# A change to a kernel

A Trainium2 kernel in raw Bass. Each change is traced through the code before it is run; then its result is given, and at the end why.

## The inputs

From the reference program:

~~~python
kernel_name = 'mk_decoder_preln_d1_seqx_r4_7b4e37'
~~~

The reference program's inputs, by name, type and shape:

~~~text
x: float32 [2, 512, 1024]
ctx_4096: float32 [2, 1024, 1024]
L0_attn_Wq: float32 [1024, 4096]
L0_attn_Wk: float32 [1024, 1024]
L0_attn_Wv: float32 [1024, 1024]
L0_attn_Wo: float32 [4096, 1024]
L0_xattn_x1_scale: float32 [1]
L0_xattn_x1_zp: float32 [1]
L0_xattn_x2_scale: float32 [1]
L0_xattn_x2_zp: float32 [1]
L0_ffn_A_w: float32 [512, 1024]
L0_ffn_B_w: float32 [1024, 512]
L0_ffn_Wq_w: float32 [16, 1024]
L0_ffn_keys: float32 [64, 16]
~~~

## The kernel

This version passes the check below. Parts that the changes do not touch are left out, as marked.

~~~python
from contextlib import ExitStack
import numpy as np
import concourse.bass as bass
from concourse import mybir
BACC = {"dynamic_dma_scratch_size": 2048}
P = 128
ALU = mybir.AluOpType
ACT = mybir.ActivationFunctionType
F32 = mybir.dt.float32
F32R = mybir.dt.float32r
BF16 = mybir.dt.bfloat16
HEAD = 128
GROUPS = 8
HPG = 4
ROPE_THETA = 10000.0
EPS = 1e-5
EXPERTS, RANK, TOP_K, ROUTER = 64, 8, 16, 16
# ... lines 18 to 20 left out
NEVER = -3.0e38
# ... lines 22 to 24 left out
XI = {p: n for n, p in enumerate(PROD)}
PANELS, TURNED = 4, 2
# ... lines 27 to 30 left out
QUARTER = {"A00": 0, "A10": 1, "A01": 2, "A11": 3}
# ... lines 32 to 37 left out
TILES = 8 * PANELS
SCORE_AT = {3: (0, 0), 2: (1, 0), 1: (2, 0), 0: (1, 384)}
# ... lines 40 to 43 left out
CHUNKS = ((0, (0,)), (512, (1, 3)), (1024, (2,)))
CHUNK_WIDTH = (512, 512, 256)
UNITS = 64
HALVES = 16
SEQ = ("P1", "P6", "P2", "P7", "P5", "P4", "P3")
NARROW_HEADS = ([("q", h) for h in range(4, 16, 2)] + [("k", 4)] + [("q", h) for h in range(16, 26, 2)] + [("k", 6)]
                + [("q", h) for h in range(26, 32, 2)])
NARROW = len(NARROW_HEADS)
JOBS = 7 * NARROW
PLACES = [(1, 1)] + [(u, p) for u in range(2, UNITS)
                     for p in ((0, 1, 2) if u in (4, 8, 12, 16) else (0,) if u == 52 else (0, 1))]
# ... lines 55 to 68 stand in the diff
    KT = D // P
    TT = NB * S // P
    TPB = TT // NB
    H = S
# ... lines 73 to 75 left out
    def hold(es, mark=""):
        def sb(name, shape, dt):
            return es.enter_context(nc.sbuf_tensor(name, shape, dt))
        def sem(name):
            return es.enter_context(nc.semaphore(mark + name))
        return sb, sem
    with ExitStack() as whole:
        sb, _ = hold(whole)
# ... lines 84 to 94 left out
        banks = whole.enter_context(nc.psum_tensor("banks", [P, 8, 512], F32))
        qk_dram = nc.dram_tensor("qk_dram", [GROUPS * (HPG + 1), NB, P, H], F32, kind="Internal").ap()
# ... lines 97 to 99 left out
        with ExitStack() as first:
            sb1, _ = hold(first)
            resid = sb1("resid", [P, TT, D], F32)
            raw = sb1("raw", [P, 2, D], F32)
            proj = (sb1("xc", [P, 7, 2, KT // 2, H], F32R), sb1("wraw", [P, 2, 4, D], F32),
                    sb1("wring", [P, 2, 3, D], F32R), sb1("ta", [P, D], F32),
                    sb1("cos", [P, H], F32), sb1("sin", [P, H], F32))
        with ExitStack() as second:
            sb2, _ = hold(second)
            kv_raw = sb2("kv_raw", [P, 2, H], F32)
            q_raw = sb2("q_raw", [P, 2, H], F32)
            q_first = sb2("q_hi", [P, 2, H], F32R)
            q_made = sb2("q_made", [P, 2, H], F32)
# ... lines 113 to 125 stand in the diff
            n_turn = sb2("n_turn", [P, 2, H], F32)
            lo_a = sb2("nring_lo_a", [P, 2, H], F32R)
            lo_b = sb2("nring_lo_b", [P, 2, H], F32R)
            n_ta = sb2("n_ta", [P, H], F32)
            n_p1 = sb2("n_p1", [P, H], F32)
            sb2("tables_kept", [P, 2 * H], F32)
# ... lines 132 to 138 stand in the diff
            sb3("raw_kept", [P, 2 * D], F32)
            w00 = sb3("w00", [P, 2 * PAIRS, H], F32)
            w11 = sb3("w11", [P, 2 * PAIRS, H], F32)
            w10 = sb3("w10", [P, 2 * PAIRS, H], F32)
            w01 = sb3("w01", [P, 2 * PAIRS, H], F32)
# ... lines 144 to 148 left out
        with ExitStack() as es:
            sb4, _ = hold(es)
# ... lines 151 to 187 left out
def row_scale_in(nc, moments, lnw, ts, var_ready):
    nc.vector.tensor_scalar(lnw[:, 0, ts], moments[:, ts, 1], EPS, None, ALU.add).then_inc(var_ready, 1)
def row_scale_out(nc, lnw, rstd, ts, link):
    link(nc.vector.reciprocal(lnw[:, 2, ts], lnw[:, 1, ts]))
    link(nc.vector.tensor_tensor(lnw[:, 3, ts], lnw[:, 0, ts], lnw[:, 2, ts], ALU.mult))
    link(nc.vector.tensor_tensor(lnw[:, 2, ts], lnw[:, 3, ts], lnw[:, 1, ts], ALU.add))
    link(nc.vector.tensor_scalar(lnw[:, 3, ts], lnw[:, 2, ts], 0.5, None, ALU.mult))
    link(nc.vector.reciprocal(rstd[:, ts], lnw[:, 3, ts]))
def attention(nc, held, es, x_t, Wq, Wk, Wv, Wo, cos_in, sin_in, quant_in, ctx_rows, qk_dram, v_dram, o_dram,
              A_w, B_w, proj, heads, narrow, outp, resid, ident, identb, stats, moments, rstd, lnw, mean_rstd, scal,
              calc, scl, one, raw, a_rows, b_rows, q2, banks, KT, TT, TPB, H):
    _, sem = held
    SCALE = float(HEAD) ** -0.5
    D = KT * P
# ... lines 202 to 208 stand in the diff
    turned = banks[:, 3:5, :]
    mixed = banks[:, 5, :]
# ... lines 211 to 226 left out
    st = [sem(f"stored{n}") for n in range(4)]
    kv_in, q_in = sem("kv_in"), [sem(f"q_in{n}") for n in range(2)]
    kv_hi, kv_lo, q_hi, q_lo = sem("kv_hi"), sem("kv_lo"), sem("q_hi"), sem("q_lo")
    score_done, masked_done, exp_done = sem("score_done"), sem("masked_done"), sem("exp_done")
    inv_done, prob_done, wide_done = sem("inv_done"), sem("prob_done"), sem("wide_done")
# ... lines 232 to 238 stand in the diff
    s_added = {n: sem(f"added_{n}") for n in ("S1", "S2", "S3", "S4")}
    w00_in, w10_in, w11_in, w01_in = ([sem(f"w{n}_in{q}") for q in range(2)] for n in ("00", "10", "11", "01"))
    o_in = [sem(f"o_in{n}") for n in range(2)]
# ... lines 242 to 248 stand in the diff
    def alpha(s, fb):
        return banks[:, (6 if s % 2 and s != LASTP else 0) + fb, :]
# ... lines 251 to 254 left out
    def product_bank(s, p, fb):
        if p in ("P1", "P2"):
            return alpha(s, fb)
        return gamma(s, fb) if p in ("P5", "P3") else beta(fb)
# ... lines 259 to 289 left out
    def batch_of(u):
        return (u % 8) // 4
    def jobs_of(u):
        return [JOB_AT[u, p] for p in (0, 1, 2) if (u, p) in JOB_AT]
# ... lines 294 to 301 stand in the diff
        return banks[:, 6 + j % 2, :]
# ... lines 303 to 314 stand in the diff
    def o_names(u):
# ... lines 316 to 321 stand in the diff
        return banks[:, 4 * (m % 2) + 2 * tp:4 * (m % 2) + 2 * tp + 2, :]
    def w01_pair(q):
        return w01[:, 2 * q:2 * q + 2, :]
    def w_pair(m, q):
        return {"P2": w10, "P3": w11, "P6": w11, "P7": w00, "P4": w10}[OUT[m]][:, 2 * q:2 * q + 2, :]
    def out_factor(m, q):
        return w01_pair(q) if OUT[m] == "P5" else w_pair(m, q)
    STEPS = PAIRS * len(OUT)
    block = es.enter_context(nc.Block())
    @block.sync
    def _(sp):
        def load_w(s, names):
            W, col = (Wk, 0) if s == 0 else (Wq, 0) if s < TURNED else (Wv, s - TURNED)
            for name in names:
                f0 = col * 512 + int(name[1]) * 256
                k0 = int(name[2]) * 512
                sp.dma_start(quarter(s, name).rearrange("p (k c) -> p k c", k=KH),
                             W[k0:k0 + 512, f0:f0 + 256].rearrange("(k p) c -> p k c", p=P)
                             ).then_inc(w_in[s % 2][QUARTER[name]], 16)
        def store(s, c, fb):
# ... lines 342 to 344 left out
            if s < TURNED:
                head = (GROUPS if s else 0) + 2 * i + fb
                sp.dma_start(qk_dram[head, j], qst[slot_of(n)]).then_inc(st[slot_of(n)], 16)
            else:
                f0 = (s - TURNED) * 512 + i * 256
                sp.dma_start(v_dram[j * H + fb * 256:j * H + fb * 256 + 256, f0:f0 + 256]
                             .rearrange("(a p) c -> p a c", p=P),
                             qst[slot_of(n)].rearrange("p (a c) -> p a c", c=256)).then_inc(st[slot_of(n)], 16)
        def load_kv(h):
            g, b = h // 2, h % 2
# ... lines 355 to 362 stand in the diff
                         ).then_inc(kv_in, 16)
        def load_q(u):
# ... lines 365 to 393 stand in the diff
                sp.dma_start(o_dram[name][o_place(u)[1]], o_st[u % 2][:]).then_inc(o_kept[u % 2], 16)
        def load_wo(part, head, half, arrived, q):
            k0 = (head + 2 * q) * HEAD
            sp.dma_start(part[:, 2 * q:2 * q + 2, :],
                         Wo[k0:k0 + 2 * HEAD, half * 512:half * 512 + 512]
                         .rearrange("(k p) c -> p k c", p=P)).then_inc(arrived[q // 4], 16)
        def load_wo_early(n):
            which, q = n // PAIRS, n % PAIRS
            if n % PAIRS == 0:
                sp.wait_ge(job_done, JOBS - (4, 1, 3, 0)[which])
            if which == 0:
                load_wo(w00, 0, 0, w00_in, q)
            elif which == 1:
                load_wo(w10, 2 * PAIRS, 0, w10_in, q)
            elif which == 2:
                load_wo(w11, 2 * PAIRS, 1, w11_in, q)
            else:
                load_wo(w01, 0, 1, w01_in, q)
# ... lines 412 to 436 left out
        def load_ctx(n):
            if n >= 2:
                sp.wait_ge(c_quant, n - 1)
            sp.dma_start(raw[:, n % 2, :], ctx_rows[n * P:(n + 1) * P, :]).then_inc(ctx_in[n % 2], 16)
# ... lines 441 to 452 left out
        for s, c in BLOCKS:
            if (s, c) == (LASTP, "C10"):
                sp.wait_ge(p_done, done(LASTP, "P2", 1))
                for n in range(4):
                    sp.wait_ge(st[n], 16 * (TILES - 8) // 4)
# ... lines 458 to 464 left out
            if s + 2 < PANELS and c == "C10":
                sp.wait_ge(w_lo, AT[s, "P5"])
                load_w(s + 2, ("A11",))
                sp.wait_ge(w_lo, AT[s, "P3"])
                load_w(s + 2, ("A10",))
            if s + 2 < PANELS and c == "C11":
                sp.wait_ge(w_lo, AT[s, "P3"] + 1)
                load_w(s + 2, ("A00", "A01"))
            if (s, c) == (LASTP, "C10"):
                sp.wait_ge(w_lo, len(ORDER))
                load_narrow(0)
                load_narrow(1)
        early = 0
        for u in range(1, UNITS):
            if u + 2 < UNITS:
                load_q(u + 2)
            if u % 4 == 1 and half_of(u) + 1 < HALVES:
                load_kv(half_of(u) + 1)
            if (u - 1, 0) in JOB_AT:
                keep_turned(JOB_AT[u - 1, 0])
            if u >= 2:
                keep_out(u - 2)
            for j in jobs_of(u):
                if j % 7 == 6 and j // 7 + 2 < NARROW:
                    load_narrow(j // 7 + 2)
            for p in (1, 2):
                if (u - 1, p) in JOB_AT:
                    keep_turned(JOB_AT[u - 1, p])
# ... lines 493 to 522 stand in the diff
                m = 2 * (n - 4)
                sp.dma_start(b_rows[:, m:m + 2, :], B_w[m * P:(m + 2) * P, :].rearrange("(n p) c -> p n c", p=P)
# ... lines 525 to 527 left out
    def _(pool):
# ... lines 529 to 543 left out
        def weight_sum(s, name):
            use = 16 * (s // 2 + 1)
# ... lines 546 to 548 left out
                nc.gpsimd.tensor_tensor(ta[:], quarter(s, "A10"), quarter(s, "A11"), ALU.add).then_inc(w_sum, 1)
            elif name == "S3":
                nc.gpsimd.tensor_tensor(quarter(s, "A10"), quarter(s, "A00"), quarter(s, "A10"),
                                        ALU.subtract).then_inc(w_sum, 1)
            elif name == "S2":
                pool.wait_ge(w_sum, 4 * s + SUMS["S3"])
                nc.gpsimd.tensor_tensor(quarter(s, "A00"), ta[:], quarter(s, "A00"), ALU.subtract).then_inc(w_sum, 1)
            else:
                pool.wait_ge(w_sum, 4 * s + SUMS["S2"])
                nc.gpsimd.tensor_tensor(quarter(s, "A01"), quarter(s, "A01"), quarter(s, "A00"),
                                        ALU.subtract).then_inc(w_sum, 1)
        def turn_sum(n):
            t = n % TPB
            if n < TPB:
                pool.wait_ge(t3_sum, t + 1)
                nc.gpsimd.tensor_tensor(right(t, 0), right(t, 0), left(t, 0), ALU.subtract).then_inc(t_sum, 1)
            elif n < 2 * TPB:
                pool.wait_ge(t_sum, t + 1)
                nc.gpsimd.tensor_tensor(left(t, 0), right(t, 1), left(t, 0), ALU.add).then_inc(t_sum, 1)
            else:
                pool.wait_ge(t_sum, TPB + t + 1)
                pool.wait_ge(fill_turned, TPB + t + 1)
                nc.gpsimd.tensor_tensor(left(t, 1), left(t, 1), left(t, 0), ALU.subtract).then_inc(t_sum, 1)
        def k_low(h):
            pool.wait_ge(kv_hi, 2 * h + 1)
            nc.gpsimd.tensor_tensor(kT[1][:, h % 2, :], kv_raw[:, 0, :], as32(kT[0][:, h % 2, :]),
                                    ALU.subtract).then_inc(kv_lo, 1)
        def v_low(h):
            pool.wait_ge(kv_hi, 2 * h + 2)
            nc.gpsimd.tensor_tensor(vv[1][:, h % 2, :, :], kv_raw[:, 1, :].rearrange("p (j c) -> p j c", c=HEAD),
                                    as32(vv[0][:, h % 2, :, :]), ALU.subtract).then_inc(kv_lo, 1)
        def q_low(u):
            pool.wait_ge(q_hi, u + 1)
            nc.gpsimd.tensor_tensor(qh[1][:, u % 2, :], q_raw[:, u % 2, :], as32(qh[0][:, u % 2, :]),
# ... lines 583 to 621 stand in the diff
                pool.wait_ge(s_added[name], 16 * before)
            nc.gpsimd.dma_start(out=o_dram[name][k:k + 4].rearrange("k p c -> (k p) c"),
                                in_=o_dram[source][k:k + 4].rearrange("k p c -> (k p) c"),
                                accum_op=ALU.add, max_dma_last_dim=8192).then_inc(s_added[name], 16)
# ... lines 626 to 699 left out
    def _(act):
# ... lines 701 to 705 left out
        def ln_scale(t):
            act.wait_ge(scaled_mean, 1 if t < TPB else 2)
            nc.scalar.activation(resid[:, t, :], resid[:, t, :], ACT.Identity, bias=mean_rstd[:, t:t + 1],
                                 scale=rstd[:, t:t + 1]).then_inc(ln_out_a, 1)
# ... lines 710 to 721 left out
        def keep_p1(s):
            for fb in range(2):
                act.wait_ge(p_done, done(s, "P1", fb))
                nc.scalar.copy(p1_copy(s, fb), alpha(s, fb)).then_inc(p1_read, 1)
        def k_high(h):
            act.wait_ge(kv_in, 32 * h + 32)
            nc.scalar.copy(kT[0][:, h % 2, :], kv_raw[:, 0, :]).then_inc(kv_hi, 1)
# ... lines 729 to 731 left out
        def q_high(u):
# ... lines 733 to 735 left out
            nc.scalar.copy(qh[0][:, u % 2, :], q_raw[:, u % 2, :]).then_inc(q_hi, 1)
        def narrow_high(j):
            e, p = j // 7, SEQ[j % 7]
            if j < 2:
                act.wait_ge(p_done, done(LASTP, "P4", 1))
            elif j < 4:
                act.wait_ge(p_done, done(LASTP, "P5", 1))
# ... lines 743 to 752 stand in the diff
                nc.scalar.copy(n_p1[:], job_bank(j)).then_inc(job_p1, 1)
        def first_high(f):
            q = f % PAIRS
# ... lines 756 to 762 stand in the diff
            act.wait_ge(w00_in[q // 4], 64)
            nc.scalar.copy(ob[0][:, f % 2, :, :], w00[:, 2 * q:2 * q + 2, :]).then_inc(fb_hi, 1)
        def keep_first(f):
            if f % PAIRS == PAIRS - 1:
                act.wait_ge(first_done, f + 1)
                for n in range(2):
                    nc.scalar.copy(p1[:, 2 * (f // PAIRS) + n, :], banks[:, 6 + n, :]).then_inc(first_read, 1)
        def step_high(s):
            m, q = s // PAIRS, s % PAIRS
# ... lines 772 to 774 left out
            else:
                act.wait_ge(step_done, s - 1)
            nc.scalar.copy(oa[0][:, s % 2, :, :], oraw[:, s % 2, :, :]).then_inc(oa_hi, 1)
            if m == 0:
# ... lines 779 to 786 stand in the diff
                act.wait_ge(turn_done, 3 * u + c + 1)
                if c == 0 and u > 0:
                    act.wait_ge(mix_done, u)
                nc.scalar.copy(pT[0][:, CHUNKS[c][0]:CHUNKS[c][0] + CHUNK_WIDTH[c]],
                               turned_chunk(turned, mixed, c)).then_inc(pT_hi, 1)
        def exps(u):
# ... lines 793 to 800 stand in the diff
            nc.scalar.activation(prob[:, 0:512], prob[:, 0:512], ACT.Identity, scale=inv[:, 3:4]).then_inc(wide_done, 1)
        def keep_out(u):
# ... lines 803 to 805 left out
            nc.scalar.activation(o_st[u % 2][:], mixed[:], ACT.Identity,
                                 scale=-1.0 if batch_of(u) else 1.0).then_inc(o_copied, 1)
        def scale_ctx(n):
            act.wait_ge(ctx_in[n % 2], 16 * (n // 2 + 1))
            nc.scalar.activation(raw[:, n % 2, :], raw[:, n % 2, :], ACT.Identity, bias=Z2, scale=R2
# ... lines 811 to 885 left out
        for t in range(2):
            nc.scalar.activation(raw[:, t, :], resid[:, t, :], ACT.Identity, bias=scl[:, 1, t:t + 1],
                                 scale=scl[:, 0, t:t + 1])
    @block.vector
    def _(dve):
# ... lines 891 to 946 left out
        def c11(s, fb):
# ... lines 948 to 950 left out
            if s < TURNED:
                nc.vector.tensor_tensor(alpha(s, fb), gamma(s, fb), u_copy(s, 3, fb), ALU.add).then_inc(c11_read, 1)
            else:
                slot_free(n)
                nc.vector.tensor_tensor(qst[slot_of(n)], gamma(s, fb), u_copy(s, 3, fb), ALU.add).then_inc(c11_read, 1)
# ... lines 956 to 961 left out
        def c01(s, fb):
            n = tile_no(s, "C01", fb)
            dve.wait_ge(p_done, done(s, "P3", fb))
            dve.wait_ge(u_read, 4 * s + fb + 1)
            if s < TURNED:
                link(nc.vector.tensor_tensor(gamma(s, fb), gamma(s, fb), u_copy(s, 2, fb), ALU.add))
                rope(gamma(s, fb), n)
# ... lines 969 to 980 stand in the diff
                return
            dve.wait_ge(job_done, j + 1)
            dve.wait_ge(job_p1, e + 1)
# ... lines 984 to 1004 stand in the diff
            row_scale_out(nc, lnw, rstd, ts, link)
            link(nc.vector.tensor_scalar(scl[:, 0, ts], rstd[:, ts], calc[:, 0:1], None, ALU.mult))
            link(nc.vector.tensor_tensor(lnw[:, 2, ts], moments[:, ts, 0], scl[:, 0, ts], ALU.mult))
            nc.vector.tensor_scalar(scl[:, 1, ts], lnw[:, 2, ts], -1.0, scal[:, 1:2], ALU.mult,
                                    ALU.add).then_inc(scl_done, 1)
        def probs_low(u):
            for c in range(3):
                sl = slice(CHUNKS[c][0], CHUNKS[c][0] + CHUNK_WIDTH[c])
                dve.wait_ge(pT_hi, 3 * u + c + 1)
                nc.vector.tensor_tensor(pT[1][:, sl], turned_chunk(turned, mixed, c), as32(pT[0][:, sl]),
                                        ALU.subtract).then_inc(pT_lo, 1)
        def peaks(u):
            for n, i in enumerate(TILE_ORDER):
# ... lines 1018 to 1021 left out
                nc.vector.tensor_tensor_reduce(
                    out=prob[:, PROB_AT[i]:PROB_AT[i] + w], in0=score[:, s, c:c + w], in1=mask[:, H - w:H],
                    scale=-SCALE, scalar=-NEVER, op0=ALU.add, op1=ALU.min,
                    accum_out=shift[:, i:i + 1]).then_inc(masked_done, 1)
        def normalise(u):
            dve.wait_ge(exp_done, 4 * u + 1)
            nc.vector.reciprocal(inv[:, 3:4], total[:, 3:4]).then_inc(inv_done, 1)
            dve.wait_ge(exp_done, 4 * u + 4)
            nc.vector.reciprocal(inv[:, 0:3], total[:, 0:3]).then_inc(inv_done, 1)
# ... lines 1031 to 1037 stand in the diff
            dve.wait_ge(fb_hi, f + 1)
            nc.vector.tensor_tensor(ob[1][:, f % 2, :, :], w00[:, 2 * q:2 * q + 2, :], as32(ob[0][:, f % 2, :, :]),
                                    ALU.subtract).then_inc(fb_lo, 1)
        def step_low(s):
            m, q = s // PAIRS, s % PAIRS
            dve.wait_ge(oa_hi, s + 1)
            nc.vector.tensor_tensor(oa[1][:, s % 2, :, :], oraw[:, s % 2, :, :], as32(oa[0][:, s % 2, :, :]),
                                    ALU.subtract).then_inc(oa_lo, 1)
            dve.wait_ge(ob_hi, s + 1)
            nc.vector.tensor_tensor(ob[1][:, s % 2, :, :], out_factor(m, q), as32(ob[0][:, s % 2, :, :]),
                                    ALU.subtract).then_inc(ob_lo, 1)
        def wt(m, q):
            b00, b10, b11, b01 = (w00[:, 2 * q:2 * q + 2, :], w10[:, 2 * q:2 * q + 2, :], w11[:, 2 * q:2 * q + 2, :],
# ... lines 1051 to 1062 stand in the diff
        def rows(b, half, tp):
            t = TPB * b + 2 * tp
            return resid[:, t:t + 2, half * 512:half * 512 + 512]
        def p1_pair(tp):
            return p1[:, 2 * tp:2 * tp + 2, :]
        def read_banks(m):
            p = OUT[m]
            dve.wait_ge(step_done, PAIRS * (m + 1))
            for tp in range(2):
                b = step_banks(m, tp)
                if p == "P2":
# ... lines 1074 to 1076 left out
                    nc.vector.tensor_tensor(rows(0, 0, tp), b, rows(0, 0, tp), ALU.add).then_inc(out_read, 1)
                elif p == "P3":
                    nc.vector.tensor_tensor(rows(0, 1, tp), b, rows(0, 1, tp), ALU.add).then_inc(out_read, 1)
                elif p == "P6":
                    nc.vector.tensor_tensor(p1_pair(tp), p1_pair(tp), b, ALU.subtract).then_inc(out_read, 1)
# ... lines 1082 to 1171 left out
        for u in range(UNITS):
# ... lines 1173 to 1190 left out
            if (u, 0) in JOB_AT:
                read_job(JOB_AT[u, 0])
            if (u + 1, 0) in STEP_AT:
                first_weight_low(STEP_AT[u + 1, 0])
        probs_low(UNITS - 1)
        first_weight_low(FIRST_STEPS - 1)
# ... lines 1197 to 1209 stand in the diff
        row_scale_in(nc, moments, lnw, slice(0, TPB), var_ready)
        quant_rows(0)
        read_banks(5)
    @block.tensor
    def _(pe):
        pe.wait_ge(ident_made, 2)
        def fill(f):
            p, t = FILLS[f]
            if p in ("P1", "P2"):
# ... lines 1219 to 1234 left out
            for k in range(KH):
                ins = nc.tensor.transpose(fill_bank(f)[:, k, :], src[:, k * P:(k + 1) * P], ident[:])
# ... lines 1237 to 1240 left out
        def product(s, p, fbs=(0, 1)):
            n = AT[s, p]
            opens = p in ("P1", "P6", "P5")
            for fb in fbs:
# ... lines 1245 to 1265 left out
                for tt in ((None,) if s < TURNED else (2 * fb, 2 * fb + 1)):
                    for k in range(KH):
                        for i, (a, c) in enumerate(PASSES):
                            first = opens and k == 0 and i == 0
                            if tt is None:
                                ins = nc.tensor.matmul(dst, wring[:, a, n % 3, k * 256 + fb * P:k * 256 + (fb + 1) * P],
                                                       xc[:, XI[p], c, k, :], start=first,
                                                       stop=(k == KH - 1 and i == 2), skip_group_check=True)
                            else:
                                ins = nc.tensor.matmul(dst[:, (tt % 2) * 256:(tt % 2) * 256 + 256],
# ... lines 1276 to 1280 left out
        def scores(u):
# ... lines 1282 to 1289 left out
            for i in TILE_ORDER:
                w = P * (i + 1)
                s, c = SCORE_AT[i]
                for p, (a, e) in enumerate(PASSES):
                    ins = nc.tensor.matmul(score[:, s, c:c + w], qh[a][:, u % 2, i * P:(i + 1) * P],
                                           kT[e][:, h % 2, 0:w], start=(p == 0), stop=(p == 2))
                ins.then_inc(score_done, 1)
        def turn_probs(u):
# ... lines 1298 to 1302 left out
            for c in range(3):
                dst = turned_chunk(turned, mixed, c)
                for j in CHUNKS[c][1]:
                    for i in range(j, TPB):
                        col = KEYS_AT[j] - CHUNKS[c][0] + (i - j) * P
                        ins = nc.tensor.transpose(dst[:, col:col + P],
                                                  prob[:, PROB_AT[i] + j * P:PROB_AT[i] + (j + 1) * P], ident[:])
                ins.then_inc(turn_done, 1)
        def mix(u):
# ... lines 1312 to 1314 left out
            for j in range(TPB):
                w = H - j * P
                for p, (a, c) in enumerate(PASSES):
                    ins = nc.tensor.matmul(mixed[:, j * P:H], vv[a][:, h % 2, j, :],
# ... lines 1319 to 1321 left out
        def job(j):
# ... lines 1323 to 1333 left out
            for k in range(KH):
                for n, (a, c) in enumerate(PASSES):
                    ins = nc.tensor.matmul(job_bank(j), n_ring(a, j)[:, k * P:(k + 1) * P], xc[:, XI[p], c, k, :],
# ... lines 1337 to 1339 left out
        def first_step(f):
# ... lines 1341 to 1347 left out
            for k in range(2):
                for n in range(2):
                    for i, (a, c) in enumerate(PASSES):
                        ins = nc.tensor.matmul(banks[:, 6 + n, :], oa[a][:, f % 2, k, n * P:(n + 1) * P],
# ... lines 1352 to 1359 left out
        def step(s):
# ... lines 1361 to 1371 left out
            for k in range(2):
                for t in range(TPB):
                    for i, (a, c) in enumerate(PASSES):
                        ins = nc.tensor.matmul(step_bank(m, t), oa[a][:, s % 2, k, t * P:(t + 1) * P],
# ... lines 1376 to 1426 left out
def mix_and_experts(nc, held, es, out_t, Wr, keys, resid, ident, identb, stats, moments, rstd, lnw, mean_rstd,
                    scal, calc, scl, one, raw, a_rows, b_rows, q2, banks, KT, TT, TPB, H):
    sb, sem = held
    D = KT * P
    N = EXPERTS * RANK
    NT = N // P
    NB = TT // TPB
# ... lines 1434 to 1458 left out
    HALF = (EXPERTS + N) // 2
# ... lines 1460 to 1481 left out
    peak_done, exp_done = sem("peak_done"), sem("exp_done_e")
# ... lines 1483 to 1503 left out
    PB = {f: n for n, f in enumerate(pb_order)}
# ... lines 1505 to 1516 left out
    def _(sp):
# ... lines 1518 to 1522 left out
        for half in range(2):
            sl = slice(half * 512, half * 512 + 512)
# ... lines 1525 to 1528 left out
    def _(pool):
# ... lines 1530 to 1535 left out
    def _(act):
# ... lines 1537 to 1539 left out
        def scale_tile(t):
# ... lines 1541 to 1543 left out
            nc.scalar.activation(v1[:, t % 2, :], resid[:, t, :], ACT.Identity, bias=scl[:, 1, t:t + 1],
                                 scale=scl[:, 0, t:t + 1]).then_inc(v_scaled, 1)
# ... lines 1546 to 1901 left out
    cos = np.cos(freqs).T
    sin = np.sin(freqs).T
# ... lines 1904 to 1920 left out
~~~

## The check

Each version is built for the chip and then run in the instruction-level simulator with its race detector on. The run must end, and the outputs must be finite and agree with the reference within bounds. A version can fail by a data race, a semaphore race, a deadlock, NaN or inf, wrong values, a read of memory that it has not written, or a refusal by the build. The simulator fills memory that was never written with NaN and refuses most reads of bytes that still belong to an earlier tile.

## Change 1, to the kernel above

~~~diff
--- before.py
+++ after.py
@@ -55,14 +55,13 @@
 JOB_AT = {pl: j for j, pl in enumerate(PLACES[:JOBS])}
 JOB_UNIT = [u for u, p in PLACES[:JOBS]]
 LAST_JOB_UNIT = JOB_UNIT[-1]
-TURNS = {"P2": 0, "P5": 1, "P4": 2, "P3": 3}
-TURN_OF = {(0, 0): 0, (1, 1): 1, (1, 0): 2, (0, 1): 3}
+TURNS = {"P4": 0, "P3": 1}
 FACTOR = {"P1": "A00", "P2": "A01", "P6": "A00", "P7": "A10", "P4": "A11", "P3": "A01"}
 OUT = ("P2", "P3", "P6", "P7", "P5", "P4")
 PAIRS = 8
 FIRST_STEPS = 2 * PAIRS
 STEP_AT = {(u, p): 2 * n + p for n, u in enumerate(range(UNITS + 1 - PAIRS, UNITS + 1)) for p in (0, 1)}
-EARLY = 28
+EARLY = 2 * PAIRS
 O_STORES = {(0, 0): ("A00", "S2", "S3", "S4"), (1, 0): ("S1",), (0, 1): ("A01",), (1, 1): ("N11",)}
 def build(nc, x, ctx_in, Wq, Wk, Wv, Wo, x1s, x1z, x2s, x2z, A_w, B_w, Wr, keys, cos_in, sin_in, out):
     NB, S, D = x.shape
@@ -113,13 +112,13 @@
             prob = sb2("prob", [P, 1280], F32)
             pT = [sb2(f"pT_{n}", [P, 1280], F32R) for n in ("hi", "lo")]
             small = sb2("small", [P, 256], F32)
-            sb2("unused", [P, H], F32)
+            n_sin = sb2("n_sin", [P, H], F32)
             o_st = [sb2("o_st0", [P, H], F32)]
             q_second = sb2("q_lo", [P, 2, H], F32R)
             sb2("xc_kept", [P, 7 * 2 * (KT // 2) * H], F32)
             kT = [sb2(f"kT_{n}", [P, 2, H], F32R) for n in ("hi", "lo")]
             vv = [sb2(f"v_{n}", [P, 2, TPB, HEAD], F32R) for n in ("hi", "lo")]
-            nraw = sb2("nraw", [P, 2, 4, H], F32)
+            nraw = sb2("nraw", [P, 2, 2, KT // 2, 4, 64], F32)
             n_u = sb2("n_u", [P, 2, H], F32)
             hi_a = sb2("nring_hi_a", [P, 2, H], F32R)
             hi_b = sb2("nring_hi_b", [P, 2, H], F32R)
@@ -132,7 +131,7 @@
             o_st.append(sb2("o_st1", [P, H], F32))
             mask = sb2("mask", [P, H], F32)
             heads = (kv_raw, q_raw, [q_first, q_second], q_made, prob, pT, small, mask, o_st, kT, vv)
-            narrow = (nraw, ((hi_a, hi_b), (lo_a, lo_b)), n_u, n_turn, n_ta, n_p1)
+            narrow = (nraw, ((hi_a, hi_b), (lo_a, lo_b)), n_u, n_turn, n_sin, n_ta, n_p1)
         with ExitStack() as third:
             sb3, _ = hold(third)
             sb3("resid_kept", [P, TT * D], F32)
@@ -202,7 +201,7 @@
     KH = KT // 2
     xc, wraw, wring, ta, cos, sin = proj
     kv_raw, q_raw, qh, q_made, prob, pT, small, mask, o_st, kT, vv = heads
-    nraw, nrings, n_u, n_turn, n_ta, n_p1 = narrow
+    nraw, nrings, n_u, n_turn, n_sin, n_ta, n_p1 = narrow
     w00, w11, w10, w01, oa, p1, ob, oraw = outp
     shift, total, inv = (small[:, n:n + 4] for n in (0, 4, 8))
     score = banks[:, 0:3, :]
@@ -232,7 +231,7 @@
     turn_done, pT_hi, pT_lo = sem("turn_done"), sem("pT_hi"), sem("pT_lo")
     mix_done, o_copied = sem("mix_done"), sem("o_copied")
     o_kept = [sem(f"o_kept{n}") for n in range(2)]
-    n_in = [[sem(f"n_in{n}{q}") for q in range(4)] for n in range(2)]
+    n_in = [[sem(f"n_in{n}{q}") for q in range(2)] for n in range(2)]
     n_sum, n_hi, n_lo = sem("n_sum"), sem("n_hi"), sem("n_lo")
     job_done, job_p1, job_read, turn_made = sem("job_done"), sem("job_p1"), sem("job_read"), sem("turn_made")
     q_kept = [sem(f"q_kept{n}") for n in range(2)]
@@ -242,7 +241,7 @@
     fa_hi, fb_hi, fa_lo, fb_lo = sem("fa_hi"), sem("fb_hi"), sem("fa_lo"), sem("fb_lo")
     first_done, first_read = sem("first_done"), sem("first_read")
     oa_hi, ob_hi, oa_lo, ob_lo = sem("oa_hi"), sem("ob_hi"), sem("oa_lo"), sem("ob_lo")
-    step_done, out_read, wt_sum = sem("step_done"), sem("out_read"), sem("wt_sum")
+    step_done, out_read, wt_first, wt_sum = sem("step_done"), sem("out_read"), sem("wt_first"), sem("wt_sum")
     Z2, R2 = scal[:, 3:4], calc[:, 1:2]
     def as32(ap):
         return ap.bitcast(F32)
@@ -294,8 +293,8 @@
     def narrow_head(e):
         kind, head = NARROW_HEADS[e]
         return (Wk, head, head) if kind == "k" else (Wq, head, GROUPS + head)
-    def turn_of(kind, head, b):
-        return 4 * NARROW_HEADS.index((kind, head - head % 2)) + TURN_OF[head % 2, b]
+    def panel_of(kind, head):
+        return NARROW_HEADS.index((kind, head - head % 2))
     def steps_of(u):
         return [STEP_AT[u, p] for p in (0, 1) if (u, p) in STEP_AT]
     def job_bank(j):
@@ -303,12 +302,15 @@
     def n_ring(part, j):
         return nrings[part][j % 4 // 2][:, j % 2, :]
     def n_quarter(e, name):
-        return nraw[:, e % 2, QUARTER[name], :]
+        cols = slice(1, 3) if name[1] == "1" else slice(0, 4, 3)
+        return nraw[:, e % 2, int(name[2]), :, cols, :]
+    def split(ap):
+        return ap.rearrange("p (k a c) -> p k a c", k=KH, a=2)
     def n_factor(j):
         p = SEQ[j % 7]
-        return n_ta[:] if p == "P5" else n_quarter(j // 7, FACTOR[p])
-    def turn_needed(u):
-        return turn_of("q", 4 * (u // 8) + u % 4, batch_of(u))
+        return split(n_ta[:]) if p == "P5" else n_quarter(j // 7, FACTOR[p])
+    def made_half(b, i):
+        return (n_u[:, 1, :] if i else n_sin[:]) if b else n_turn[:, i, :]
     def o_place(u):
         k = 4 * (u // 8) + u % 4
         return k // (2 * PAIRS), k % (2 * PAIRS)
@@ -316,6 +318,9 @@
         return O_STORES[batch_of(u), o_place(u)[0]]
     def o_count(u):
         return 16 * sum(len(o_names(v)) for v in range(u % 2, u + 1, 2))
+    def score_tile(i):
+        s, c = SCORE_AT[i]
+        return score[:, s, c:c + P * (i + 1)]
     def step_bank(m, t):
         return banks[:, 4 * (m % 2) + t, :]
     def step_banks(m, tp):
@@ -355,8 +360,7 @@
             if h >= 1:
                 sp.wait_ge(kv_lo, 2 * h)
             if g >= HPG:
-                n = turn_of("k", g, b)
-                sp.wait_ge(q_kept[n % 2], 16 * (n // 2 + 1))
+                sp.wait_ge(q_kept[b], 64 * (panel_of("k", g) + 1))
             sp.dma_start(kv_raw[:, 0, :], qk_dram[g, b]).then_inc(kv_in, 16)
             sp.dma_start(kv_raw[:, 1, :].rearrange("p (j c) -> p j c", c=HEAD),
                          v_dram[b * H:(b + 1) * H, g * HEAD:(g + 1) * HEAD].rearrange("(j p) c -> p j c", p=P)
@@ -365,29 +369,27 @@
             if u >= 2:
                 sp.wait_ge(q_lo, u - 1)
             if u >= 8:
-                n = turn_needed(u)
-                sp.wait_ge(q_kept[n % 2], 16 * (n // 2 + 1))
+                sp.wait_ge(q_kept[batch_of(u)], 64 * (panel_of("q", 4 * (u // 8) + u % 4) + 1))
             sp.dma_start(q_raw[:, u % 2, :], qk_dram[GROUPS + 4 * (u // 8) + u % 4, batch_of(u)]
                          ).then_inc(q_in[u % 2], 16)
         def load_narrow(e):
             if e >= 2:
                 sp.wait_ge(n_lo, 7 * (e - 1))
-            for name in ("A00", "A10", "A11", "A01"):
-                W, head, _ = narrow_head(e)
-                f0 = (head + int(name[1])) * HEAD
-                k0 = int(name[2]) * 512
-                sp.dma_start(n_quarter(e, name).rearrange("p (k c) -> p k c", k=KH),
-                             W[k0:k0 + 512, f0:f0 + HEAD].rearrange("(k p) c -> p k c", p=P)
-                             ).then_inc(n_in[e % 2][QUARTER[name]], 16)
+            W, head, _ = narrow_head(e)
+            for k in range(2):
+                sp.dma_start(nraw[:, e % 2, k].rearrange("p k a c -> p k (a c)"),
+                             W[k * 512:k * 512 + 512, head * HEAD:(head + 2) * HEAD].rearrange("(k p) c -> p k c", p=P)
+                             ).then_inc(n_in[e % 2][k], 16)
         def keep_turned(j):
             if SEQ[j % 7] not in TURNS:
                 return
-            e, t = j // 7, TURNS[SEQ[j % 7]]
-            n = 4 * e + t
-            i, b = {0: (0, 0), 1: (1, 1), 2: (1, 0), 3: (0, 1)}[t]
-            sp.wait_ge(turn_made, n + 1)
-            sp.dma_start(qk_dram[narrow_head(e)[2] + i, b], q_made[:, n % 2, :]
-                         ).then_inc(q_kept[n % 2], 16)
+            e, b = j // 7, TURNS[SEQ[j % 7]]
+            head = narrow_head(e)[2]
+            sp.wait_ge(turn_made, 2 * e + b + 1)
+            for n, (x, y) in enumerate(((0, 1), (1, 0))):
+                rows = slice(64 * n, 64 * n + 64)
+                sp.dma_start(qk_dram[head + n, b, 64 * x:64 * x + 64], made_half(b, 0)[rows, :]).then_inc(q_kept[b], 16)
+                sp.dma_start(qk_dram[head + n, b, 64 * y:64 * y + 64], made_half(b, 1)[rows, :]).then_inc(q_kept[b], 16)
         def keep_out(u):
             sp.wait_ge(o_copied, u + 1)
             for name in o_names(u):
@@ -493,30 +495,33 @@
             for f in steps_of(u + 1):
                 load_first(f)
             if u > JOB_UNIT[JOBS - 5]:
-                for n in range(early, min(early + 3, EARLY)):
+                for n in range(early, min(early + 2, EARLY)):
                     load_wo_early(n)
-                early = min(early + 3, EARLY)
+                early = min(early + 2, EARLY)
         keep_out(UNITS - 2)
         load_step(0)
         load_step(1)
         keep_out(UNITS - 1)
         sp.wait_ge(mix_done, UNITS)
-        rest = list(range(early, 4 * PAIRS))
+        for n in range(early, EARLY):
+            load_wo_early(n)
         for s in range(2, STEPS):
             load_step(s)
-            for n in rest[3 * (s - 2):3 * (s - 1)]:
-                load_wo_early(n)
-            if 4 <= s < 4 + TT:
-                t = s - 4
+            if s < 2 + PAIRS:
+                load_wo_early(2 * PAIRS + s - 2)
+                load_wo_early(3 * PAIRS + s - 2)
+            for t in {10: (0, 1), 11: (2, 3), 14: (4,), 16: (5,), 18: (6,), 20: (7,)}.get(s, ()):
                 sp.dma_start(resid[:, t, :], x_t[t]).then_inc(x_in[t], 16)
-            n = s - 4 * PAIRS + 2
-            if n == 0:
+            if s == 4 * PAIRS - 4:
                 sp.wait_ge(o_kept[0], o_count(UNITS - 2))
-            if 0 <= n < 2 * KT:
+                load_ctx(0)
+                load_ctx(1)
+            n = s - 4 * PAIRS
+            if 2 <= n < 2 * KT:
                 load_ctx(n)
             n = s - 4 * PAIRS - 1
             if n == 0:
-                sp.wait_ge(wt_sum, 4 * PAIRS)
+                sp.wait_ge(wt_sum, 3 * PAIRS)
             if 0 <= n < 4:
                 sp.dma_start(a_rows[:, n, :], A_w[n * P:(n + 1) * P, :]).then_inc(rows_in, 16)
             elif 4 <= n < 8:
@@ -583,39 +588,40 @@
                                     ALU.subtract).then_inc(q_lo, 1)
         def narrow_low(j):
             pool.wait_ge(n_hi, j + 1)
-            nc.gpsimd.tensor_tensor(n_ring(1, j), n_factor(j), as32(n_ring(0, j)), ALU.subtract).then_inc(n_lo, 1)
+            nc.gpsimd.tensor_tensor(split(n_ring(1, j)), n_factor(j), split(as32(n_ring(0, j))), ALU.subtract
+                                    ).then_inc(n_lo, 1)
             if j % 7 == 0:
                 e = j // 7
                 pool.wait_ge(n_lo, j + 1)
                 pool.wait_ge(n_sum, 4 * e + SUMS["S3"])
-                nc.gpsimd.tensor_tensor(n_quarter(e, "A00"), n_ta[:], n_quarter(e, "A00"),
+                nc.gpsimd.tensor_tensor(n_quarter(e, "A00"), split(n_ta[:]), n_quarter(e, "A00"),
                                         ALU.subtract).then_inc(n_sum, 1)
         def narrow_sums(j):
             e, use = j // 7, 16 * (j // 14 + 1)
             if j % 7 == 0:
                 if e:
                     pool.wait_ge(n_lo, 7 * (e - 1) + SEQ.index("P5") + 1)
-                pool.wait_ge(n_in[e % 2][QUARTER["A10"]], use)
-                pool.wait_ge(n_in[e % 2][QUARTER["A11"]], use)
-                nc.gpsimd.tensor_tensor(n_ta[:], n_quarter(e, "A10"), n_quarter(e, "A11"), ALU.add).then_inc(n_sum, 1)
+                pool.wait_ge(n_in[e % 2][0], use)
+                pool.wait_ge(n_in[e % 2][1], use)
+                nc.gpsimd.tensor_tensor(split(n_ta[:]), n_quarter(e, "A10"), n_quarter(e, "A11"), ALU.add).then_inc(n_sum, 1)
                 nc.gpsimd.tensor_tensor(n_quarter(e, "A10"), n_quarter(e, "A00"), n_quarter(e, "A10"),
                                         ALU.subtract).then_inc(n_sum, 1)
             elif j % 7 == 6:
-                pool.wait_ge(n_in[e % 2][QUARTER["A01"]], use)
                 pool.wait_ge(n_sum, 4 * e + SUMS["S2"])
                 nc.gpsimd.tensor_tensor(n_quarter(e, "A01"), n_quarter(e, "A01"), n_quarter(e, "A00"),
                                         ALU.subtract).then_inc(n_sum, 1)
         def turn_added(j):
             if SEQ[j % 7] not in TURNS:
                 return
-            n = 4 * (j // 7) + TURNS[SEQ[j % 7]]
-            pool.wait_ge(job_read, 6 * (j // 7) + j % 7)
-            if n >= 2:
-                pool.wait_ge(q_kept[n % 2], 16 * (n // 2))
-            else:
-                pool.wait_ge(st[2 + n], 16 * ((TILES - 8) // 4 + 4))
-            nc.gpsimd.tensor_tensor(q_made[:, n % 2, :], n_turn[:, 0, :], n_turn[:, 1, :], ALU.add
-                                    ).then_inc(turn_made, 1)
+            e, b = j // 7, TURNS[SEQ[j % 7]]
+            pool.wait_ge(job_read, 6 * e + j % 7)
+            x, y = made_half(b, 0), made_half(b, 1)
+            if b:
+                nc.gpsimd.tensor_tensor(x, q_made[:, 1, :], x, ALU.subtract)
+                nc.gpsimd.tensor_tensor(y, y, q_made[:, 0, :], ALU.add).then_inc(turn_made, 1)
+            else:
+                nc.gpsimd.tensor_tensor(x, x, q_made[:, 0, :], ALU.subtract)
+                nc.gpsimd.tensor_tensor(y, q_made[:, 1, :], y, ALU.add).then_inc(turn_made, 1)
         def accumulate(name, source, g, before):
             k = 4 * (g % 4)
             if before:
@@ -743,10 +749,10 @@
             else:
                 act.wait_ge(job_done, j - 3)
             if p in ("P1", "P2", "P4"):
-                act.wait_ge(n_in[e % 2][QUARTER[FACTOR[p]]], 16 * (e // 2 + 1))
+                act.wait_ge(n_in[e % 2][int(FACTOR[p][2])], 16 * (e // 2 + 1))
             else:
                 act.wait_ge(n_sum, 4 * e + SUMS[{"P6": "S2", "P7": "S3", "P5": "S1", "P3": "S4"}[p]])
-            nc.scalar.copy(n_ring(0, j), n_factor(j)).then_inc(n_hi, 1)
+            nc.scalar.copy(split(n_ring(0, j)), n_factor(j)).then_inc(n_hi, 1)
         def keep_job(j):
             if SEQ[j % 7] == "P1":
                 act.wait_ge(job_done, j + 1)
@@ -756,7 +762,7 @@
             act.wait_ge(o_in[f % 2], 16 * (f // 2 + 1))
             if f == 0:
                 act.wait_ge(job_done, JOBS)
-                act.wait_ge(turn_made, 4 * NARROW)
+                act.wait_ge(turn_made, 2 * NARROW)
             if f >= 2:
                 act.wait_ge(first_done, f - 1)
             nc.scalar.copy(oa[0][:, f % 2, :, 0:256], oraw[:, f % 2, :, 0:256]).then_inc(fa_hi, 1)
@@ -779,8 +785,10 @@
                 act.wait_ge(w10_in[q // 4], 64)
             elif m == 1:
                 act.wait_ge(w11_in[q // 4], 64)
-            else:
-                act.wait_ge(wt_sum, PAIRS * {"P6": 1, "P7": 2, "P5": 0, "P4": 3}[OUT[m]] + q + 1)
+            elif OUT[m] == "P5":
+                act.wait_ge(wt_first, q + 1)
+            else:
+                act.wait_ge(wt_sum, PAIRS * {"P6": 0, "P7": 1, "P4": 2}[OUT[m]] + q + 1)
             nc.scalar.copy(ob[0][:, s % 2, :, :], out_factor(m, q)).then_inc(ob_hi, 1)
         def probs_high(u):
             for c in range(3):
@@ -793,8 +801,9 @@
             for n, i in enumerate(TILE_ORDER):
                 sl = slice(PROB_AT[i], PROB_AT[i] + P * (i + 1))
                 act.wait_ge(masked_done, 4 * u + n + 1)
-                nc.scalar.activation(prob[:, sl], prob[:, sl], ACT.Exp, bias=shift[:, i:i + 1], scale=-1.0,
-                                     accum_out=total[:, i:i + 1]).then_inc(exp_done, 1)
+                nc.scalar.activation(prob[:, sl] if n == 0 else score_tile(i), prob[:, sl], ACT.Exp,
+                                     bias=shift[:, i:i + 1], scale=-1.0, accum_out=total[:, i:i + 1]
+                                     ).then_inc(exp_done, 1)
         def normalise_wide(u):
             act.wait_ge(inv_done, 2 * u + 1)
             act.wait_ge(exp_done, 4 * u + 1)
@@ -969,12 +978,9 @@
             else:
                 slot_free(n)
                 nc.vector.tensor_tensor(qst[slot_of(n)], gamma(s, fb), u_copy(s, 2, fb), ALU.add).then_inc(made, 1)
-        def job_turn(b, n):
-            if n >= 1:
-                dve.wait_ge(turn_made, n)
-            nc.vector.tensor_tensor(n_turn[0:64, 0, :], b[64:128, :], sin[64:128, :], ALU.mult)
-            nc.vector.tensor_tensor(n_turn[64:128, 0, :], b[0:64, :], sin[0:64, :], ALU.mult)
-            nc.vector.tensor_tensor(n_turn[:, 1, :], b, cos[:], ALU.mult).then_inc(job_read, 1)
+        def job_turned(b, with_sin, with_cos):
+            nc.vector.tensor_tensor(with_sin, b, sin[:], ALU.mult)
+            nc.vector.tensor_tensor(with_cos, b, cos[:], ALU.mult).then_inc(job_read, 1)
         def read_job(j):
             e, p, b = j // 7, SEQ[j % 7], job_bank(j)
             if p == "P1":
@@ -984,21 +990,31 @@
             if p == "P6":
                 nc.vector.tensor_tensor(n_u[:, 0, :], b, n_p1[:], ALU.add).then_inc(job_read, 1)
             elif p == "P7":
+                if e:
+                    dve.wait_ge(q_kept[1], 64 * e)
                 nc.vector.tensor_tensor(n_u[:, 1, :], b, n_p1[:], ALU.add).then_inc(job_read, 1)
             elif p == "P2":
-                job_turn(b, 4 * e + TURNS[p])
+                if e:
+                    dve.wait_ge(q_kept[0], 64 * e)
+                job_turned(b, made_half(0, 1), made_half(0, 0))
             elif p == "P5":
                 dve.wait_ge(job_read, 6 * e + 3)
                 nc.vector.tensor_tensor(n_u[:, 0, :], b, n_u[:, 0, :], ALU.add)
                 link(nc.vector.tensor_tensor(b, b, n_u[:, 1, :], ALU.add))
-                job_turn(b, 4 * e + TURNS[p])
+                job_turned(b, made_half(1, 0), made_half(1, 1))
             elif p == "P4":
+                if e:
+                    dve.wait_ge(turn_made, 2 * e)
+                else:
+                    for n in (2, 3):
+                        dve.wait_ge(st[n], 16 * ((TILES - 8) // 4 + 4))
                 link(nc.vector.tensor_tensor(b, b, n_p1[:], ALU.add))
-                job_turn(b, 4 * e + TURNS[p])
+                job_turned(b, q_made[:, 0, :], q_made[:, 1, :])
             else:
                 dve.wait_ge(job_read, 6 * e + 4)
+                dve.wait_ge(turn_made, 2 * e + 1)
                 link(nc.vector.tensor_tensor(b, b, n_u[:, 0, :], ALU.add))
-                job_turn(b, 4 * e + TURNS[p])
+                job_turned(b, q_made[:, 0, :], q_made[:, 1, :])
         def quant_rows(h):
             ts = slice(h * TPB, (h + 1) * TPB)
             dve.wait_ge(root_ready, h + 3)
@@ -1031,7 +1047,7 @@
             dve.wait_ge(inv_done, 2 * u + 2)
             for i in TILE_ORDER[1:]:
                 sl = slice(PROB_AT[i], PROB_AT[i] + P * (i + 1))
-                ins = nc.vector.tensor_scalar(prob[:, sl], prob[:, sl], inv[:, i:i + 1], None, ALU.mult)
+                ins = nc.vector.tensor_scalar(prob[:, sl], score_tile(i), inv[:, i:i + 1], None, ALU.mult)
             ins.then_inc(prob_done, 1)
         def first_weight_low(f):
             q = f % PAIRS
@@ -1051,12 +1067,12 @@
                                   w01_pair(q))
             if m == 0:
                 dve.wait_ge(w01_in[q // 4], 64)
-                nc.vector.tensor_tensor(b01, b01, b00, ALU.subtract).then_inc(wt_sum, 1)
+                nc.vector.tensor_tensor(b01, b01, b00, ALU.subtract).then_inc(wt_first, 1)
             elif m == 1:
-                dve.wait_ge(wt_sum, q + 1)
+                dve.wait_ge(wt_first, q + 1)
                 nc.vector.tensor_tensor(b11, b11, b01, ALU.subtract).then_inc(wt_sum, 1)
             elif m == 2:
-                dve.wait_ge(wt_sum, PAIRS + q + 1)
+                dve.wait_ge(wt_sum, q + 1)
                 nc.vector.tensor_tensor(b00, b11, b00, ALU.subtract).then_inc(wt_sum, 1)
             else:
                 nc.vector.tensor_tensor(b10, b10, b11, ALU.subtract).then_inc(wt_sum, 1)
@@ -1197,13 +1213,15 @@
         for s in range(STEPS):
             m, q = s // PAIRS, s % PAIRS
             step_low(s)
-            if m < 4:
+            if 4 <= s < 4 + PAIRS:
+                wt(0, s - 4)
+            if 1 <= m < 4:
                 wt(m, q)
-            else:
+            elif m >= 4:
                 quant_ctx(s - 4 * PAIRS)
-            if m >= 1 and q == 1:
+            if m >= 1 and q == (6 if m == 1 else 1):
                 read_banks(m - 1)
-            if m >= 1 and q == 2:
+            if m >= 1 and q == (7 if m == 1 else 2):
                 add_copies(m - 1)
             if m == 5 and 3 <= q < 3 + TPB:
                 row_stats(nc, resid, stats, moments, q - 3, link)
~~~

### Trace

1. Hunks in order.
- Constants: `TURNS` shrinks to P4 and P3, `TURN_OF` goes, and `EARLY` goes from 28 to 16.
- Buffers: `unused` becomes `n_sin`, and `nraw` is reshaped.
- Semaphores: `n_in` goes from 4 to 2 per slot, and `wt_first` is new.
- Helpers: `panel_of`, `n_quarter` with strided 64-column groups, `split`, `made_half`, `score_tile`.
- SP: `load_kv` and `load_q` wait on `q_kept[b]` in steps of 64. `load_narrow` issues two DMAs and `keep_turned` four. The late loads are re-paced.
- Pool: views through `split`, and `turn_added` combines in place.
- ACT: `narrow_high`, the waits of `first_high` and `step_high`, and `exps` writing into PSUM.
- DVE: `job_turned`, the `read_job` waits, `normalise` reading PSUM, and the `wt` and `read_banks` placement.

2. Do the sizes hold? Old `nraw` is 2·4·512·4 = 16384 bytes per partition. New is 2·2·4·4·64·4 = 16384. `n_sin` takes the 2048 bytes of `unused`, so no offset moves. `slice(0, 4, 3)` picks groups 0 and 3, `slice(1, 3)` picks 1 and 2, giving [128, 4, 2, 64]. `split` makes the same shape from 512 columns. Three free dims fit the tensor pattern, and all of these operands are in SBUF, so Pool may use them.

3. Is the rotation right? The old code makes the low half `b_lo*cos + b_hi*sin[64:128]`, so the table's upper half carries the minus sign. Block 0 (B0) is head0-low over head1-high; block 1 (B1) is head0-high over head1-low.
- Batch 0: P2 leaves B0·cos in `n_turn[:,0]` and B0·sin in `n_turn[:,1]`. P4 leaves B1·sin and B1·cos in `q_made`. Pool forms B0·cos − B1·sin and B1·cos + B0·sin.
- Batch 1: P5 leaves B1·sin in `n_sin` and B1·cos in `n_u[:,1]`. P3 leaves B0·sin and B0·cos in `q_made`. Pool forms the same two combinations.
With the signed table both heads come out right. `(0, 1), (1, 0)` in `keep_turned` places the four 64-row pieces correctly.

4. Are the reused buffers guarded? `q_made` is rewritten by P4 after `turn_made >= 2*e` and by P3 after `2*e + 1`. P2 rewrites `n_turn` after `q_kept[0] >= 64*e`. P7 rewrites `n_u[:,1]` after `q_kept[1] >= 64*e`, and P5 rewrites `n_sin` later on the same queue. P5 reads `n_u[:,1]` inside `link(...)` before overwriting it. The `st` waits for slots 2 and 3 moved from Pool to DVE together with the first write of `q_made`. These lines close the SBUF hazards. Who last held the bytes of `n_sin` in the projection phase is in left-out lines.

5. Do the stores reach DRAM before SP needs them? Running `PLACES`: job 0 at (1,1); unit 2 has jobs 1, 2; unit 3 has 3, 4; unit 4 has 5, 6, 7; unit 5 has 8, 9; unit 6 has 10, 11; unit 7 has 12, 13; unit 8 has 14, 15, 16. In `SEQ`, P2 is index 2, P4 index 5 and P3 index 6. So the batch 0 store of panel e now happens at job 7e+5: job 5 for panel 0, job 12 = (7,0) for panel 1.

6. The first `load_q` with a `q_kept` wait is `load_q(8)`, issued at SP `u = 6`. Head 4, batch 0, panel 0, so `q_kept[0] >= 64`. Job 5 = (4,0) is kept at SP `u = 5`. This one passes. `load_q(9)` at `u = 7` is head 5, the same panel, and passes too.

7. `load_q(10)` is issued at SP `u = 8`. Head is 4·1 + 2 = 6 and batch is (10 % 8)//4 = 0. `panel_of("q", 6)` is 1, so SP waits for `q_kept[0] >= 128`. Who brings the second 64? Only `keep_turned(12)`. In the loop the order is

`if u + 2 < UNITS: load_q(u + 2)` ... `if (u - 1, 0) in JOB_AT: keep_turned(JOB_AT[u - 1, 0])`.

Job 12 is at (7,0), so `keep_turned(12)` is called in this same iteration, `u = 8`, after `load_q(10)`. Stores issued up to `u = 7` cover jobs up to 11, of which only job 5 is a P4, so the semaphore stands at 64.

8. Could another increment rescue it? `q_kept[0]` is incremented only in `keep_turned` with b = 0, four DMAs of 16 per panel. All these stores are on SP's own stream, and SP stands at the wait ahead of the one it needs. The old version waited here for turn 4·1 + 0, the P2 of panel 1, job 9 = (5,1), kept at SP `u = 6`. That slack went when the batch 0 pair was stored only at P4. SP waits for itself for ever; the q tile of unit 10 never arrives, and the other engines stop behind it. No timing avoids this.

9. `exps` and `score_tile`. ACT now writes tiles 2, 1 and 0 to PSUM. `SCORE_AT` puts tile 2 at (1, 0) and tile 0 at (1, 384), both in bank 1. The exp of the earlier of these tiles waits only for its own `masked_done`, while DVE may still be reading the other in `peaks`. The Trainium skill's PSUM page says two engines on one bank and quadrant collide even at disjoint columns. `TILE_ORDER` and lines 1018 to 1021 are left out, so an additional ordering wait cannot be excluded. Likewise the waits that keep `scores(u+1)` off these banks until `normalise` has read them are left out. This stays possible, not established, and would come earlier in time.

10. Output weights. `wt(0, ·)` runs at s = 4..11 and increments `wt_first`; `wt(1, q)` at s = 8+q waits `wt_first >= q + 1`, already issued on DVE. P6, P7 and P4 wait for `wt_sum` 0, 8 and 16 plus q + 1, matching three rounds of 8, and `3 * PAIRS` is the total. No fault in these counts.

11. Weighing. The cycle in step 7 follows from printed lines alone and holds on every schedule. The bank 1 overlap depends on unseen waits and on whether disjoint columns are reported. The forecast is a hang: SP stuck in `load_q(10)` at `q_kept[0] >= 128`, ahead of its own `keep_turned(12)`.

Verdict before the run: it deadlocks (chance of passing: 3 in 100).

### Result

The version failed with a data race.

~~~text
PsumBankConflict: PSUM bank conflict (core 0): Activation WRITE(banks) and the earlier DVE READ(banks) both use PSUM bank 1, partitions 0-31, and nothing orders them: the earlier instruction is DVE instruction #195 and engine Activation is only synchronized with DVE instructions through #194.
Prior Instruction I-4838 : DVE TENSOR_TENSOR_REDUCE_ADD_MIN out=[dt.float32@prob_set+1152:[[1280, 128], [1, 128]], dt.float32@small_set:[[256, 128], [1, 1]]] in=[dt.float32@banks_set+896:[[4096, 128], [1, 128]], dt.float32@mask_set+384:[[512, 128], [1, 128]], 300000000000000000000000000000000000000, -0.08838834764831845] isa_opcode=174 verify=True op_name=TENSOR_TENSOR_REDUCE_ADD_MIN rd1_en=True subdim=0 shape=CustomDveShape.TTSS imm2=0.0 row=1 perf_max=0 stateful=False 
Current Instruction I-2090 : ACT Activation wait:S[masked_done]>=2 out=[dt.float32@banks_set+512:[[4096, 128], [1, 384]], dt.float32@small_set+6:[[256, 128], [1, 1]]] in=[dt.float32@prob_set+512:[[1280, 128], [1, 384]], dt.float32@small_set+2:[[256, 128], [1, 1]], -1, 0] func=ActivationFunctionType.Exp  update:S[exp_done]++1
~~~

## Trying a fix

The message sets `exps`, writing tile 2 to bank 1 after `masked_done` >= 2, against DVE #195, reading tile 0 there at column 384. That wait covers DVE only through #194. Step 9 left this possible; writing `score_tile(i)` set it off. Since `peaks` never waits for these exps in printed code, waiting for all four peaks before the first PSUM write separates the engines. Step 7's hang would follow. Recounting `PLACES` finds the same slip thrice more: `load_kv(12)` precedes `keep_turned(89)` at SP `u = 45`, `load_q(50)` precedes `keep_turned(96)` at 48, and `load_q(58)` precedes `keep_turned(110)` at 56. Each load must follow its store. Delaying only the loads whose final job lies in unit `u - 1` keeps the order of the others.

~~~diff
--- before.py
+++ after.py
@@ -296,4 +296,12 @@
     def panel_of(kind, head):
         return NARROW_HEADS.index((kind, head - head % 2))
+    def kept_late(u, kind, head, b):
+        return PLACES[7 * panel_of(kind, head) + 5 + b][0] >= u - 1
+    def q_late(u):
+        v = u + 2
+        return 8 <= v < UNITS and kept_late(u, "q", 4 * (v // 8) + v % 4, batch_of(v))
+    def kv_late(u):
+        h = half_of(u) + 1
+        return HPG <= h // 2 < GROUPS and kept_late(u, "k", h // 2, h % 2)
     def steps_of(u):
         return [STEP_AT[u, p] for p in (0, 1) if (u, p) in STEP_AT]
@@ -479,10 +487,12 @@
         early = 0
         for u in range(1, UNITS):
-            if u + 2 < UNITS:
+            if u + 2 < UNITS and not q_late(u):
                 load_q(u + 2)
-            if u % 4 == 1 and half_of(u) + 1 < HALVES:
+            if u % 4 == 1 and half_of(u) + 1 < HALVES and not kv_late(u):
                 load_kv(half_of(u) + 1)
             if (u - 1, 0) in JOB_AT:
                 keep_turned(JOB_AT[u - 1, 0])
+            if u % 4 == 1 and half_of(u) + 1 < HALVES and kv_late(u):
+                load_kv(half_of(u) + 1)
             if u >= 2:
                 keep_out(u - 2)
@@ -493,4 +503,6 @@
                 if (u - 1, p) in JOB_AT:
                     keep_turned(JOB_AT[u - 1, p])
+            if q_late(u):
+                load_q(u + 2)
             for f in steps_of(u + 1):
                 load_first(f)
@@ -801,5 +813,5 @@
             for n, i in enumerate(TILE_ORDER):
                 sl = slice(PROB_AT[i], PROB_AT[i] + P * (i + 1))
-                act.wait_ge(masked_done, 4 * u + n + 1)
+                act.wait_ge(masked_done, 4 * u + (1 if n == 0 else 4))
                 nc.scalar.activation(prob[:, sl] if n == 0 else score_tile(i), prob[:, sl], ACT.Exp,
                                      bias=shift[:, i:i + 1], scale=-1.0, accum_out=total[:, i:i + 1]
~~~

All peak reads of a unit now finish before ACT writes its score banks, and the four late loads stand behind the stores they await. No semaphore increment or buffer changes. The delayed loads could still meet a consumer placed early in a left-out loop. The larger risk is `scores(u + 1)`: left-out waits ahead of it must protect the new PSUM values until `normalise` has read them. Passing is somewhat more likely than not. Chance of passing: 57 in 100.

The patched version passed the check.

The run confirms that the two edits together pass, though not on a chip. The new `masked_done` wait cures the bank fault. It also holds the tile 2 and tile 0 exps for tile 1's peak in bank 2, which the fault does not ask for: the message shows tile 0's peak directly after tile 2's, so `masked_done` >= 3 would cover both tiles of bank 1. The reordered loads follow the recounted `PLACES`, but no run tested them alone or showed the hang. Only three q loads and one kv load move; the kv count takes `half_of`, whose body is left out, to be `u // 4`.

## Why change 1 failed

The deciding rule, in the message and on the Trainium skill's PSUM page, is that different engines must be kept apart by bank and quadrant, not by address. Before the change `exps` wrote only SBUF, so its own tile's count sufficed. On a chip overlapping accesses raise an error and the reader mostly gets wrong data. For the second fault: a wait must not stand ahead of an instruction on its own queue without which it cannot be satisfied.

The trace in hindsight. Step 9 found the colliding pair but ended "This stays possible, not established". It then called the race earlier in time, yet step 11 ranked it below the hang. The body of `exps` is printed whole and its only wait is `4 * u + n + 1`. Whichever of tiles 2 and 0 comes first, that count covers its own mask pass and not the other's. Only a wait in left-out lines, such as lines 1018 to 1021 of `peaks`, could still have ordered the pair, and the message shows that nothing does. Step 11 also doubted whether disjoint columns are reported, although the PSUM page cited in step 9 says that they collide. The race lies in unit 0, and the blocked `load_q(10)` comes only at SP `u = 8`.

The recount of steps 5 to 8 holds, so that hang was likely real but hidden behind the race; no run showed it. The patched version leaves `PLACES` alone and issues `load_q(10)` after `keep_turned(12)` in the same iteration. The trace stopped at the first blocked load instead of checking every panel.

To carry over. When an in-place SBUF result is redirected into PSUM, list every tile that shares the destination bank and check that each access by another engine to the same bank and quadrants is ordered before or after the write, disjoint columns included. When both a race and a hang are found, ask which is met first: a race in an early unit is reported before a hang in a later one. When a store moves later, recount every load that waits for it, not only the first that blocks.
